# A change to a kernel

A Trainium2 kernel in raw Bass. Each change is traced through the code before it is run; then its result is given, and at the end why.

## The inputs

The reference program's inputs, by name, type and shape:

~~~text
x: float32 [3125, 128]
src: int32 [50000]
dst: int32 [50000]
edge_weight1: float32 [50000, 1]
L1_gnn_W: float32 [128, 128]
L1_gnn_att_src: float32 [4, 32]
L1_gnn_att_dst: float32 [4, 32]
L1_gnn_bias: float32 [128]
L1_gnn_gamma: float32 [128]
L1_gnn_beta: float32 [128]
L2_gnn_W_in: float32 [128, 128]
L2_gnn_b_in: float32 [128]
L2_gnn_Wq: float32 [2, 128, 128]
L2_gnn_bq: float32 [2, 128]
L2_gnn_Wk: float32 [2, 128, 128]
L2_gnn_bk: float32 [2, 128]
L2_gnn_Wv: float32 [2, 128, 128]
L2_gnn_bv: float32 [2, 128]
L2_gnn_We: float32 [2, 1, 128]
L2_gnn_Wskip: float32 [2, 128, 128]
L2_gnn_bskip: float32 [2, 128]
L2_gnn_Wbeta: float32 [2, 384, 1]
L2_gnn_bn_gamma: float32 [2, 128]
L2_gnn_bn_beta: float32 [2, 128]
L3_gnn_Wn: float32 [128, 128]
L3_gnn_bn: float32 [128]
L3_gnn_WQ: float32 [4, 128, 128]
L3_gnn_bQ: float32 [4, 128]
L3_gnn_WK: float32 [4, 128, 128]
L3_gnn_bK: float32 [4, 128]
L3_gnn_WV: float32 [4, 128, 128]
L3_gnn_bV: float32 [4, 128]
L3_gnn_WO: float32 [4, 128, 128]
L3_gnn_bO: float32 [4, 128]
L3_gnn_ln_g: float32 [4, 128]
L3_gnn_ln_b: float32 [4, 128]
L3_gnn_Wout: float32 [128, 128]
L3_gnn_bout: float32 [128]
~~~

## The kernel

This version passes the check below. Parts that the changes do not touch are left out, as marked.

~~~python
from contextlib import ExitStack
import concourse.bass as bass
from concourse import mybir
ALU = mybir.AluOpType
ACT = mybir.ActivationFunctionType
X = mybir.AxisListType.X
F32 = mybir.dt.float32
I32 = mybir.dt.int32
BF16 = mybir.dt.bfloat16
U8 = mybir.dt.uint8
P = 128
D = 128
HEADS = 4
RANKS = 4
RING = 4
RECORDS = 8
GROUP = 5
L1_LAYERS, L2_LAYERS, L3_LAYERS = 1, 2, 4
STEPS = 16
MASKED = 1e30
UNSET = -1e29
# ... lines 22 to 25 left out
RANK_VECTOR_TILES = 12
LN_VECTOR_TILES = 15
class Count:
    def __init__(self, sem, base=0):
        self.sem, self.base, self.n = sem, base, 0
    def did(self, instruction, by=1):
        instruction.then_inc(self.sem, by)
        self.n += by
        return self.n
    def need(self, engine, mark):
        if isinstance(self.base, int) and self.base + mark == 0:
            return
        engine.wait_ge(self.sem, self.base + mark)
def spread(ap, axis, n):
    shape = list(ap.shape)
    return ap.unsqueeze(axis).to_broadcast(shape[:axis] + [n] + shape[axis:])
def program(nc, a, out):
    N = a["x"].shape[0]
    E = a["src"].shape[0]
    T = -(-N // P)
    NP = T * P
    LAST = N - (T - 1) * P
    GROUPS = T // GROUP
# ... lines 49 to 51 left out
    IC = -(-(E // RANKS + T + E // (RANKS * P) + 3 * RECORDS) // P)
    ITEMS = P * IC
    C = D // HEADS
# ... lines 55 to 57 left out
    with ExitStack() as ctx:
        def sb(name, shape, dt=F32):
            return ctx.enter_context(nc.sbuf_tensor(name, shape, dt))
        def sem(name):
            return ctx.enter_context(nc.semaphore(name))
# ... lines 63 to 70 left out
        tables = [nc.dram_tensor(f"table{n}", [NP, w], F32).ap() for n, w in enumerate(row_width)]
        x_all = sb("x_all", [P, T, D])
        h_all = sb("h_all", [P, T, D])
        stage = sb("stage", [P, T * 512])
        acc = sb("acc", [P, T * HEADS * (C + 2)])
        ta = sb("ta", [P, T, D])
        tb = sb("tb", [P, T, D])
        rows = sb("rows", [P, RING, RANKS, 256])
        prod = sb("prod", [P, RANKS, D])
        pv = sb("pv", [P, RING, RANKS, HEADS * (C + 2)])
        slot = sb("slot", [P, RING, SLOT])
        sources = sb("sources", [P, RING, RANKS])
        ident = sb("ident", [P, P])
# ... lines 84 to 89 stand in the diff
        x_id = sb("x_id", [P, T], I32)
        run_max = sb("run_max", [P, T, HEADS])
        qe = sb("qe", [P, T, HEADS])
        s = sb("s", [P, RANKS + 1, HEADS])
        s_w = sb("s_w", [P, RANKS, HEADS])
        mx = sb("mx", [P, HEADS])
# ... lines 96 to 98 left out
        htile = sb("htile", [P, GROUP, D])
        hT = sb("hT", [P, GROUP, D])
        sm = sb("sm", [P, 12, T])
        eps_ln = sb("eps_ln", [P, 1])
        ln_stats = sb("ln_stats", [P, T, 6])
        ln_mv = sb("ln_mv", [P, T, 2])
        left = sb("left", [P, T])
        n_blk = sb("n_blk", [1, 4, T])
        n_blk_i = sb("n_blk_i", [1, 2, T], I32)
# ... lines 108 to 121 left out
        ps = ctx.enter_context(nc.psum_tensor("ps", [P, 8, 512], F32))
# ... lines 123 to 137 left out
        w_in = sb("w_in", [P, 4 * D])
        b_in = sb("b_in", [P, 4 * D])
        w_out = sb("w_out", [P, D])
        v_out = sb("v_out", [P, 3 * D])
# ... lines 142 to 148 left out
        def into_L3(l):
            return into_layer([a[f"L3_gnn_W{k}"][l] for k in ("K", "V", "Q")],
                              [a[f"L3_gnn_b{k}"][l] for k in ("K", "V", "Q")])
# ... lines 152 to 155 left out
        def out_of_L3(l):
            return [(w_out[:, :], a["L3_gnn_WO"][l])] + [
                (v_out[:, k * D:(k + 1) * D], a[f"L3_gnn_{n}"][l].partition_broadcast(P))
                for k, n in enumerate(("bO", "ln_g", "ln_b"))]
        params_in = Count(sem("params_in"))
        loaded = Count(sem("loaded"))
        x_gathered = Count(sem("x_gathered"))
        out_stored = Count(sem("out_stored"))
        stored = Count(sem("stored"))
        scattered = Count(sem("scattered"))
        vector_did = Count(sem("vector_did"))
        scalar_did = Count(sem("scalar_did"))
        tensor_did = Count(sem("tensor_did"))
        pool_did = Count(sem("pool_did"))
        hots_ready, hots_used = sem("hots_ready"), sem("hots_used")
# ... lines 171 to 176 stand in the diff
        scan_gathered = [[sem(f"scan_gathered{j}_{r}") for r in range(RANKS)] for j in range(2)]
        h_copied = sem("h_copied")
        scan_did, scan_free, scan_slots_free = sem("scan_did"), sem("scan_free"), sem("scan_slots_free")
        record_did = sem("record_did")
        sources_loaded = [sem(f"sources_loaded{j}") for j in range(RING)]
        slot_loaded = [sem(f"slot_loaded{j}") for j in range(RING)]
        rows_gathered_in = [[sem(f"rows_gathered{n}_{j}") for j in range(RING)] for n in range(1 + L2_LAYERS + L3_LAYERS)]
        pool_go, sync_go, vector_go, scalar_go = sem("pool_go"), sem("sync_go"), sem("vector_go"), sem("scalar_go")
        step_did = sem("step_did")
        shifted, exp_did, summed, ring_free = sem("shifted"), sem("exp_did"), sem("summed"), sem("ring_free")
        V, A, G, Q = nc.vector, nc.scalar, nc.gpsimd, nc.sync
        def vec_op(ins):
            vector_did.need(V, vector_did.did(ins))
        def act_op(ins):
            scalar_did.need(A, scalar_did.did(ins))
        def tiles(engine, quad):
            word = engine.value_load(tile_row.bitcast(I32)[0:1, bass.ds(quad, 1)], min_val=0, max_val=0x7FFFFFFF)
            return [engine.snap((word >> (8 * j)) & 31).with_bounds(min_val=0, max_val=T - 1) for j in range(4)]
        flat = lambda t3: t3.rearrange("p t d -> p (t d)")
# ... lines 196 to 241 left out
            def _(pool):
                pool_did.did(G.memset(src_e, 0))
                pool_did.did(G.memset(w_e, 0.0))
                pool_did.did(G.memset(dst_e, NULL_KEY))
                pool_did.did(G.iota(iota_i[:, :], [[1, P]], 0, 0))
                pool_did.did(G.iota(part_i[:, :], [[0, 1]], 0, 1))
                pool_did.did(G.memset(onesf[:, :], 1.0))
# ... lines 249 to 263 left out
        with nc.Block() as block:
# ... lines 265 to 279 left out
            def _(pe):
                nc.tensor.matmul(hist, zero_b, zero_b[:, 0:T], start=True, stop=False,
                                 skip_group_check=True).then_inc(hots_used, 2)
                with pe.Fori(0, EC // CHUNK // 2) as q:
                    for b in range(2):
# ... lines 285 to 288 left out
                        mm.then_inc(hots_used, 1)
# ... lines 290 to 292 left out
            def _(pool):
                for k in range(RANKS):
                    pool_did.did(G.tensor_copy(ebs.bitcast(I32)[:, :, k], src_e[:, k:k + EC]))
                    pool_did.did(G.tensor_copy(ebs[:, :, RANKS + k], w_e[:, k:k + EC]))
            @block.sync
            def _(sp):
                pool_did.need(sp, pool_did.n)
                stored.did(sp.dma_start(edge_rows.rearrange("(p e) k -> p (e k)", p=P),
                                        ebs.rearrange("p e k -> p (e k)")), 16)
                stored.need(sp, stored.n)
# ... lines 303 to 311 left out
            def _(pool):
                pool_did.did(G.iota(n_i[:, :], [[P, T]], 0, 1))
            @block.vector
            def _(dve):
                vec_op(V.tensor_copy(cnt, hist))
                pool_did.need(dve, pool_did.n)
                vec_op(V.tensor_copy(n_rev, n_i[:, :]))
                vec_op(V.tensor_scalar(n_rev, n_rev, -1.0, 4095.0, ALU.mult, ALU.add))
                vec_op(V.tensor_scalar(key, cnt, 4095.0, 4096.0, ALU.min, ALU.mult))
                vec_op(V.tensor_tensor(key, key, n_rev, ALU.add))
            @block.tensor
            def _(pe):
                vector_did.need(pe, vector_did.n)
                nc.tensor.matmul(ps[:, 1, 0:T], below[:, :], cnt, start=True, stop=True)
                nc.tensor.matmul(ps[:, 2, 0:T], onesf[:, :], cnt, start=True, stop=True)
                tensor_did.did(nc.tensor.transpose(ps[0:T, 3, 0:P], key, ident[:, :]))
            @block.scalar
            def _(act):
                tensor_did.need(act, tensor_did.n)
                scalar_did.did(A.copy(keyT[:, :], ps[0:T, 3, 0:P]))
            @block.sync
            def _(sp):
                scalar_did.need(sp, scalar_did.n)
                stored.did(sp.dma_start(key_row, keyT[:, :]), 16)
                stored.need(sp, stored.n)
                loaded.did(sp.dma_start(flat(ta[:, :, :]), key_row.rearrange("t p -> (t p)").partition_broadcast(P)), 16)
                loaded.need(sp, loaded.n)
        keys_ready = vector_did.n + 9
        with nc.Block() as block:
            @block.vector
            def _(dve):
# ... lines 343 to 356 left out
                rest = slice(RANK_VECTOR_TILES, T)
# ... lines 358 to 360 left out
            def _(act):
                vector_did.need(act, keys_ready)
                for t in range(RANK_VECTOR_TILES, T):
                    act_op(A.activation(flat(h_all[:, :, :]), flat(ta[:, :, :]), ACT.Sign, bias=sm[:, 5, t:t + 1],
                                        accum_out=pos[:, t:t + 1]))
            @block.gpsimd
            def _(pool):
                for t in range(T):
                    vector_did.need(pool, min(keys_ready + 2 * t + 2, vector_did.n))
                    scattered.did(G.indirect_dma_start(
                        out=ranked, out_offset=bass.IndirectOffsetOnAxis(ap=pos_i[:, t:t + 1], axis=0),
                        in_=rec[:, t, :], in_offset=None), 16)
            @block.sync
            def _(sp):
                scattered.need(sp, scattered.n)
                loaded.did(sp.dma_start(rec[:, :, :], ranked.rearrange("(t p) c -> p t c", p=P)), 16)
                loaded.need(sp, loaded.n)
        def vector_block(*steps):
            with nc.Block() as block:
                @block.vector
                def _(dve):
                    for step in steps:
                        vec_op(step())
# ... lines 384 to 386 left out
                def _(sp):
                    for dst, src in copies:
                        loaded.did(sp.dma_start(dst, src), 16)
                    loaded.need(sp, loaded.n)
# ... lines 391 to 398 left out
            def _(pe):
                tensor_did.did(nc.tensor.transpose(ps[0:T, 0, 0:P], node_deg[:, :], ident[:, :]))
            @block.vector
            def _(dve):
                tensor_did.need(dve, tensor_did.n)
                vec_op(V.tensor_reduce(maxT[:, :], ps[0:T, 0, 0:P], X, ALU.max))
        with nc.Block() as block:
            @block.tensor
            def _(pe):
                tensor_did.did(nc.tensor.transpose(ps[0:1, 1, 0:T], maxT[:, :], ident[0:T, 0:T]))
            @block.vector
            def _(dve):
                tensor_did.need(dve, tensor_did.n)
                row = lambda k: n_blk[:, k, :]
                vec_op(V.tensor_scalar(row(0), ps[0:1, 1, 0:T], float(RANKS - 1), None, ALU.add))
                vec_op(V.tensor_copy(n_blk_i[:, 0, :], row(0)))
                vec_op(V.tensor_scalar(n_blk_i[:, 1, :], n_blk_i[:, 0, :], 2, None, ALU.arith_shift_right))
                vec_op(V.tensor_copy(row(0), n_blk_i[:, 1, :]))
                vec_op(V.tensor_tensor_scan(row(2), onesf[0:1, 0:T], row(0), 0.0, ALU.mult, ALU.add))
                vec_op(V.tensor_tensor(row(1), row(2), row(0), ALU.subtract))
                vec_op(V.memset(row(3), 0.0))
# ... lines 420 to 432 stand in the diff
            @block.gpsimd
            def _(pool):
                pool_did.did(G.iota(item_i[:, :], [[1, IC]], 0, IC))
        with nc.Block() as block:
            @block.tensor
            def _(pe):
                tensor_did.did(nc.tensor.matmul(ps[:, 2, 0:4 * T], onesf[0:1, :], n_blk[:, :, :].rearrange("p k t -> p (k t)"),
                                                start=True, stop=True))
            @block.vector
            def _(dve):
# ... lines 443 to 445 left out
                blocks, before, upto = per_tile[:, 0, :], per_tile[:, 1, :], per_tile[:, 2, :]
# ... lines 447 to 478 left out
            def _(pool):
                for t in range(T):
                    x_gathered.did(G.indirect_dma_start(
                        out=x_all[:, t, :], out_offset=None, in_=a["x"],
                        in_offset=bass.IndirectOffsetOnAxis(ap=x_id[:, t:t + 1], axis=0)), 16)
                x_gathered.need(pool, x_gathered.n)
# ... lines 485 to 495 left out
        def layer_norm(dst, src, relu=False, gamma=None, beta=None, stats_at=None, factors_only=False):
            stats, mean_var, rstd, shift = ln_stats[:, :, :], ln_mv[:, :, :], sm[:, 0, :], sm[:, 1, :]
            with nc.Block() as block:
                @block.vector
                def _(dve):
                    if stats_at is None:
                        for t in range(T):
                            mark = vector_did.did(V.bn_stats(stats[:, t, :], src[:, t, :]))
                        vector_did.need(dve, mark)
                    else:
                        dve.wait_ge(stats_did, stats_at)
                    for t in range(T):
                        mark = vector_did.did(V.bn_aggr(mean_var[:, t, :], stats[:, t, :]))
# ... lines 509 to 532 left out
                def _(act):
# ... lines 534 to 538 left out
                    for t in range(LN_VECTOR_TILES, T):
                        scalar_did.did(A.activation(dst[:, t, :], src[:, t, :], ACT.Relu if relu else ACT.Identity,
                                                    bias=shift[:, t:t + 1], scale=rstd[:, t:t + 1]))
        layer_norm(None, x_all[:, :, :], factors_only=True)
        TW = row_width[0]
        table_rows = stage[:, 0:T * TW].rearrange("p (t d) -> p t d", d=TW)
        y2_all = sb("y2_all", [P, T])
        index_of = sb("index_of", [P, RECORDS], I32)
        record = sb("record", [P, RECORDS, SLOT])
        with nc.Block() as block:
# ... lines 549 to 560 stand in the diff
                    sp.sem_inc(record_stored[j], 16)
        with nc.Block() as block:
            @block.scalar
            def _(act):
                for t in range(T):
                    scalar_did.did(A.activation(h_all[:, t, :], x_all[:, t, :], ACT.Relu, bias=sm[:, 1, t:t + 1],
# ... lines 567 to 575 left out
            def _(dve):
                vec_op(V.memset(table_rows[:, :, D + 1:TW], 0.0))
                n = dve.value_load(counts[0:1, 1:2], min_val=1, max_val=ITEMS // RECORDS - 2)
                with dve.Fori(0, n) as q:
                    tile_of = tiles(dve, q * 2) + tiles(dve, q * 2 + 1)
                    for j in range(RECORDS):
# ... lines 582 to 586 left out
                        rest = left[:, bass.ds(t, 1)]
# ... lines 588 to 595 left out
            def _(pool):
                n = pool.value_load(counts[0:1, 1:2], min_val=1, max_val=ITEMS // RECORDS - 2)
                with pool.Fori(0, n) as q:
                    for j in range(RECORDS):
                        pool.wait_ge(record_did, q * (5 * RECORDS) + (5 * j + 2))
                        pool.sem_inc(pool_go, 1)
                        G.indirect_dma_start(
                            out=record[:, j, 0:2 * RANKS], out_offset=None, in_=edge_rows,
                            in_offset=bass.IndirectOffsetOnAxis(ap=index_of[:, j:j + 1], axis=0)
                        ).then_inc(record_gathered[j], 16)
            @block.sync
            def _(sp):
# ... lines 608 to 614 left out
                for j in range(RECORDS):
                    sp.wait_ge(record_stored[j], n * 16 + 16)
                    sp.sem_inc(sync_go, 1)
        projections, groups_added = [0], [0]
        ln_flat = ln_stats[:, :, :].rearrange("p t k -> p (t k)")
        def project(src, weight, bias, dst_of, cols, table=None, width=0, afterwards=(), plus=None,
                    dst=None, stats=False):
            added = groups_added[0]
            groups_added[0] += GROUPS if plus is not None else 0
            base = projections[0] * T
            projections[0] += 1
            with nc.Block() as block:
                @block.scalar
                def _(act):
                    with act.Fori(0, T // GROUP) as q:
                        A.copy(htile[:, :, :].rearrange("p k d -> p (k d)"),
                               src[:, bass.ds(q * (GROUP * D), GROUP * D)]).then_inc(staged_tile, 1)
                        act.wait_ge(transposed, q + (base // GROUP + 1))
                        act.wait_ge(projected, q * GROUP + (base + 1))
                        hT_flat = hT[:, :, :].rearrange("p k d -> p (k d)")
                        A.copy(hT_flat[:, 0:4 * D], ps[:, 5, :])
                        A.copy(hT_flat[:, 4 * D:GROUP * D], ps[:, 6, 0:D]).then_inc(turned, 1)
                @block.tensor
                def _(pe):
                    with pe.Fori(0, T // GROUP) as q:
                        pe.wait_ge(staged_tile, q + (base // GROUP + 1))
                        for k in range(GROUP):
                            mm = nc.tensor.transpose(ps[:, 5 + k // 4, (k % 4) * D:(k % 4) * D + D], htile[:, k, :], ident[:, :])
                        mm.then_inc(transposed, 1)
                        pe.wait_ge(turned, q + (base // GROUP + 1))
                        for k in range(GROUP):
                            pe.wait_ge(evacuated, q * GROUP + (base + k + 1))
# ... lines 647 to 649 left out
                def _(dve):
                    with dve.Fori(0, T // GROUP) as q:
                        for k in range(GROUP):
                            dve.wait_ge(projected, q * GROUP + (base + k + 2))
# ... lines 654 to 659 left out
                        if plus is not None:
                            group = bass.ds(q * (GROUP * D), GROUP * D)
                            dve.wait_ge(evacuated, q * GROUP + (base + 2 * GROUP))
                            V.tensor_tensor(plus[:, group], plus[:, group], dst[:, group], ALU.add).then_inc(group_added, 1)
                            if stats:
                                dve.wait_ge(group_added, q + (added + 1))
                                for k in range(GROUP):
                                    V.bn_stats(ln_flat[:, bass.ds(q * (GROUP * 6) + k * 6, 6)],
                                               plus[:, bass.ds(q * (GROUP * D) + k * D, D)]).then_inc(stats_did, 1)
                    for n, step in enumerate(afterwards):
                        if n == 0:
                            dve.wait_ge(evacuated, base + GROUP + T)
# ... lines 672 to 682 left out
                elif table is not None:
                    @block.gpsimd
                    def _(pool):
                        for t in range(T):
                            pool.wait_ge(evacuated, base + GROUP + t + 1)
                            scattered.did(G.indirect_dma_start(
                                out=table, out_offset=bass.IndirectOffsetOnAxis(ap=node_id[:, t:t + 1], axis=0),
                                in_=stage[:, t * width:t * width + table.shape[1]], in_offset=None), 16)
                        scattered.need(pool, scattered.n)
        def scatter(table, width, meanwhile=()):
            with nc.Block() as block:
                @block.vector
                def _(dve):
                    for step in meanwhile:
                        vec_op(step())
                @block.gpsimd
                def _(pool):
                    for t in range(T):
                        scattered.did(G.indirect_dma_start(
                            out=table, out_offset=bass.IndirectOffsetOnAxis(ap=node_id[:, t:t + 1], axis=0),
                            in_=stage[:, t * width:t * width + table.shape[1]], in_offset=None), 16)
                    scattered.need(pool, scattered.n)
# ... lines 705 to 726 left out
        STEP = MESSAGES + RANKS * 26
        scatter(tables[0], TW, (lambda: V.memset(u_all, 0.0), lambda: V.memset(state[:, :], 0.0)))
        with nc.Block() as block:
            @block.sync
            def _(sp):
                n = sp.value_load(counts[0:1, 2:3], min_val=2, max_val=ITEMS // 2 - 1)
                with sp.Fori(0, n) as q:
                    for j in range(2):
                        sp.wait_ge(scan_slots_free, q * 2 + (j + 1))
                        sp.sem_inc(sync_go, 1)
# ... lines 737 to 741 left out
            def _(pool):
                n = pool.value_load(counts[0:1, 2:3], min_val=2, max_val=ITEMS // 2 - 1)
                with pool.Fori(0, n) as q:
                    for j in range(2):
                        pool.wait_ge(scan_slots_in[j], q * (16 * GROUP) + 16 * GROUP)
                        for r in range(RANKS):
                            pool.wait_ge(scan_free, q * (2 * RANKS) + (j * RANKS + r + 1))
                            pool.sem_inc(pool_go, 1)
# ... lines 750 to 765 left out
            def _(dve):
# ... lines 767 to 769 left out
                class Messages:
                    def __init__(self, j, pair, g):
                        self.j, self.pair, self.part = j, pair, 0
                        self.y2 = spread(y2_all[:, bass.ds(g * GROUP, GROUP)], 1, RANKS)
                    def next(self, did):
# ... lines 775 to 828 left out
                        elif part == 13:
                            V.memset(e_t3[:, 0, 0:1], 0.0).then_inc(scan_slots_free, 1)
                        self.mark = did.n
                def totals(j, g, base, ahead):
# ... lines 833 to 843 left out
                    dve.wait_ge(scan_did, base)
                    m_u, m_st, m_t2 = 0, 0, 0
                    for r in range(RANKS):
# ... lines 847 to 901 left out
                        V.memset(r_hu[:, 0:1], 0.0).then_inc(scan_free, 1)
# ... lines 903 to 918 left out
                with dve.Fori(0, n) as q:
                    base = dve.snap(q * (2 * STEP) + (ready + STEP))
# ... lines 921 to 933 left out
            def _(dve):
                vec_op(V.tensor_tensor(ta[:, :, :], total_v, h_all[:, :, :], ALU.mult))
                vec_op(V.tensor_reduce(k5, ta[:, :, :], X, ALU.add))
                vec_op(V.tensor_scalar(k4, node_deg[:, :], 1.0, None, ALU.max))
                vec_op(V.reciprocal(k4, k4))
            @block.scalar
            def _(act):
                for t in range(T):
                    scalar_did.did(A.activation(tb[:, t, :], total_v[:, t, :], ACT.Square, accum_out=k6[:, t:t + 1]))
                scalar_did.need(act, scalar_did.n)
                scalar_did.did(A.activation(nrm, k6, ACT.Sqrt))
# ... lines 945 to 964 left out
            def _(act):
                scalar_did.did(A.activation(k1, k1, ACT.Ln))
# ... lines 967 to 974 left out
            def _(act):
                scalar_did.did(A.activation(k1, k1, ACT.Tanh))
        vector_block(
# ... lines 978 to 990 left out
            lambda: V.tensor_tensor(k5, k5, k1, ALU.mult),
            lambda: V.tensor_scalar(k2, y2_all[:, :], -1.0, 1.0, ALU.mult, ALU.add),
            lambda: V.tensor_tensor(k2, k2, k1, ALU.mult),
            lambda: V.tensor_tensor(k2, k2, ratio, ALU.mult),
            lambda: V.tensor_tensor(ta[:, :, :], h_all[:, :, :], spread(k5, 2, D), ALU.mult),
            lambda: V.tensor_tensor(x_all[:, :, :], x_all[:, :, :], ta[:, :, :], ALU.add),
# ... lines 997 to 1003 stand in the diff
            Ch = D // heads
            extra = 2 if kind == "weighted" else 1
            W = heads * (Ch + extra)
# ... lines 1007 to 1012 stand in the diff
                    for dst, src in loads:
                        params_in.did(sp.dma_start(dst, src), 16)
                    n = sp.value_load(counts[0:1, 0:1], min_val=2, max_val=ITEMS // RING - 2)
                    before = sp.snap(n * phase)
                    steps_before = sp.snap(n * (phase * RING * STEPS) + (phase * STEPS + 1))
                    with sp.Fori(0, n) as q:
                        for j in range(RING):
                            item = slots[bass.ds(q * RING + j, 1), :, :].rearrange("o p k -> p (o k)")
                            sp.wait_ge(step_did, steps_before + q * (RING * STEPS) + (j * STEPS + 1))
                            sp.dma_start(sources[:, j, :], item[:, 0:RANKS]).then_inc(sources_loaded[j], 16)
                            sp.wait_ge(ring_free, before * RING + q * RING + (j + 1))
                            sp.dma_start(slot[:, j, RANKS:3 * RANKS], item[:, RANKS:3 * RANKS]).then_inc(slot_loaded[j], 16)
                    params_in.need(sp, params_in.n)
                @block.gpsimd
# ... lines 1027 to 1033 stand in the diff
                            pool.sem_inc(pool_go, 1)
                            for r in range(RANKS):
                                G.indirect_dma_start(
# ... lines 1037 to 1063 stand in the diff
                    before = dve.snap(n * phase)
                    steps_before = dve.snap(n * (phase * RING * STEPS) + ((phase + RING) * STEPS + 1))
                    def scale_sums(did, t, j):
                        sums = acc[:, bass.ds(t * (HEADS * (C + 2)), W)].rearrange("p (h c) -> p h c", h=heads)
                        return did.did(V.tensor_tensor(sums, sums, spread(alpha[:, j, 0:heads], 2, Ch + extra), ALU.mult))
                    def add_item(did, t, j, scaled, last=False):
                        sums = acc[:, bass.ds(t * (HEADS * (C + 2)), W)]
                        did.need(dve, scaled)
                        did.did(V.tensor_tensor(sums, sums, ps[:, j % 2, 0:W], ALU.add), by=STEPS - did.n if last else 1)
                    def step(quad, k, t, t_old=None):
                        first = t_old is None
                        did = Count(step_did, dve.snap(steps_before + quad * (RING * STEPS) + k * STEPS))
                        number = dve.snap(before * RING + quad * RING)
                        def op(ins):
                            did.need(dve, did.did(ins))
                        SM, S, NM = s[:, :, 0:heads], s[:, 0:RANKS, 0:heads], new_max[:, 0:heads]
                        state_m = run_max[:, :, :].rearrange("p t h -> p (t h)")[:, bass.ds(t * HEADS, heads)]
                        row = rows[:, k, :, :]
                        dve.wait_ge(step_did, did.base)
                        dve.wait_ge(rows_gathered[k], quad * (16 * RANKS) + 16 * RANKS)
                        dve.wait_ge(slot_loaded[k], (before + quad) * 16 + 16)
# ... lines 1085 to 1111 left out
                        V.tensor_tensor(dif[:, k, :, 0:heads], SM, spread(NM, 1, RANKS + 1), ALU.subtract).then_inc(shifted, 1)
                        did.did(V.tensor_tensor(state_m, NM, NM, ALU.max))
                        if not first:
                            dve.wait_ge(summed, number + k)
# ... lines 1116 to 1122 left out
                                        spread(out4[:, :, :, Ch], 3, Ch), ALU.mult).then_inc(ring_free, 1)
                        if not first:
                            add_item(did, t_old, (k - 1) % RING, scaled, last=True)
                        else:
                            V.memset(mx[:, 0:1], 0.0).then_inc(step_did, STEPS - did.n)
                    here = tiles(dve, 0)
# ... lines 1129 to 1146 stand in the diff
            Ch = D // heads
            view = acc[:, :].rearrange("p (t w) -> p t w", t=T)[:, :, 0:heads * (Ch + extra)]
            return view.rearrange("p t (h c) -> p t h c", h=heads)
        def add_to_x(what):
            vector_block(lambda: V.tensor_tensor(x_all[:, :, :], x_all[:, :, :], what, ALU.add))
        clear_sums = (lambda: V.memset(acc[:, :], 0.0),
                      lambda: V.memset(run_max[:, :, :], UNSET))
        def node_sum(src):
            with nc.Block() as block:
                @block.tensor
                def _(pe):
                    nc.tensor.matmul(ps[:, 0, 0:D], valid[:, :], src[:, T - 1, :], start=True, stop=False)
                    with pe.Fori(0, GROUPS - 1) as q:
                        for k in range(GROUP):
                            nc.tensor.matmul(ps[:, 0, 0:D], onesf[:, :], flat(src)[:, bass.ds(q * (GROUP * D) + k * D, D)],
                                             start=False, stop=False)
# ... lines 1163 to 1168 stand in the diff
        hw = table_rows[:, :, 0:D]
        a_src = table_rows[:, :, D:TW]
        sums = sums_of(HEADS, 1)
        vector_block(
            lambda: V.tensor_tensor(ta[:, :, :], hw, spread(vec["att_src"][:, :], 1, T), ALU.mult),
            lambda: V.tensor_reduce(a_src, heads_of(ta[:, :, :]), X, ALU.add))
        scatter(tables[1], TW, (
            lambda: V.tensor_tensor(ta[:, :, :], hw, spread(vec["att_dst"][:, :], 1, T), ALU.mult),
# ... lines 1177 to 1193 left out
        a_tile = lambda t: flat(ta[:, :, :])[:, bass.ds(t * D, D)]
# ... lines 1195 to 1197 left out
        sums = sums_of(HEADS, 2)
        for l in range(L2_LAYERS):
# ... lines 1200 to 1206 left out
            project(flat(h_all[:, :, :]), w_in[:, :], b_in[:, :],
                    lambda t: stage[:, bass.ds(t * W2, W2)], W2, table=tables[2 + l], width=W2,
                    afterwards=clear_sums + (
# ... lines 1210 to 1229 left out
                def _(act):
                    scalar_did.did(A.activation(gate, gate, ACT.Exp, scale=-1.0))
# ... lines 1232 to 1245 left out
                def _(act):
                    scalar_did.did(A.activation(col[:, 3, :], ps[:, 0, 0:D], ACT.Sqrt, bias=eps_ln[:, 0:1], scale=1.0 / N))
            vector_block(
                lambda: V.reciprocal(col[:, 3, :], col[:, 3, :]),
                lambda: V.tensor_tensor(col[:, 3, :], col[:, 3, :], v_gate[:, l, 3 * D:4 * D], ALU.mult),
                lambda: V.tensor_tensor(ta[:, :, :], ta[:, :, :], spread(col[:, 3, :], 1, T), ALU.mult),
                lambda: V.tensor_tensor(ta[:, :, :], ta[:, :, :], spread(v_gate[:, l, 4 * D:5 * D], 1, T), ALU.add),
                lambda: V.scalar_tensor_tensor(out=h_all[:, :, :], in0=ta[:, :, :], scalar=0.0, in1=h_all[:, :, :],
                                               op0=ALU.max, op1=ALU.add))
# ... lines 1255 to 1276 stand in the diff
    f"L2_gnn_{n}" for n in ("W_in", "b_in", "Wq", "bq", "Wk", "bk", "Wv", "bv", "We", "Wskip", "bskip", "Wbeta",
                            "bn_gamma", "bn_beta")] + [
    f"L3_gnn_{n}" for n in ("Wn", "bn", "WQ", "bQ", "WK", "bK", "WV", "bV", "WO", "bO", "ln_g", "ln_b", "Wout", "bout")]
def kernel(**inputs):
    import numpy as _np
    import concourse.bacc as _bacc
# ... lines 1283 to 1290 left out
    shape = tuple(inputs["x"].shape)
# ... lines 1292 to 1295 left out
~~~

## The check

Each version is built for the chip and then run in the instruction-level simulator with its race detector on. The run must end, and the outputs must be finite and agree with the reference within bounds. A version can fail by a data race, a semaphore race, a deadlock, NaN or inf, wrong values, a read of memory that it has not written, or a refusal by the build. The simulator fills memory that was never written with NaN and refuses most reads of bytes that still belong to an earlier tile. The race detector takes semaphore waits and drains, with what follows from them, as order. Queue order serves between TensorE's matmuls and transposes, except in the row-tile case below; on another engine it does not order a compute instruction's write after an earlier compute instruction's read, whatever the distance. It also counts as data races, when nothing orders them, two engines on one PSUM bank and 32-partition quadrant, reads included; two matmuls from different row tiles of one tiling mode into one bank and quadrant; and two Pool instructions in which different Q7 cores both read or both write the same 16 partitions, the cores being counted from each operand's start partition. A wait on an engine's compute instruction covers its earlier compute instructions. Most reads of SBUF or PSUM bytes last written under another tensor's name are refused, padding included.

## Change 1, to the kernel above

~~~diff
--- before.py
+++ after.py
@@ -84,6 +84,7 @@
         onesf = sb("onesf", [P, P])
         tile_row = sb("tile_row", [1, ITEMS], U8)
         counts = sb("counts", [1, 4], I32)
+        quads = sb("quads", [1, GROUPS + 1], I32)
         node_id = sb("node_id", [P, T], I32)
         node_start = sb("node_start", [P, T])
         node_deg = sb("node_deg", [P, T])
@@ -171,6 +172,7 @@
         transposed, turned, staged_tile = sem("transposed"), sem("turned"), sem("staged_tile")
         projected, evacuated, group_added = sem("projected"), sem("evacuated"), sem("group_added")
         stats_did = sem("stats_did")
+        finish_vector, finish_scalar, finish_tensor = sem("finish_vector"), sem("finish_scalar"), sem("finish_tensor")
         record_stored = [sem(f"record_stored{j}") for j in range(RECORDS)]
         record_gathered = [sem(f"record_gathered{j}") for j in range(RECORDS)]
         scan_slots_in = [sem(f"scan_slots_in{j}") for j in range(2)]
@@ -420,13 +422,17 @@
                 vec_op(V.tensor_reduce(n_blk[:, 3, 0:GROUPS], row(0).rearrange("p (g k) -> p g k", k=GROUP), X, ALU.max))
                 vec_op(V.tensor_tensor_scan(n_blk[:, 3, GROUPS:2 * GROUPS], onesf[0:1, 0:GROUPS],
                                             n_blk[:, 3, 0:GROUPS], 0.0, ALU.mult, ALU.add))
-                vec_op(V.tensor_copy(n_blk_i[:, 0, 0:1], n_blk[:, 2, T - 1:T]))
-                vec_op(V.tensor_scalar(n_blk_i[:, 0, 1:2], n_blk[:, 2, T - 1:T], float(RING - 1), None, ALU.add))
+                vec_op(V.tensor_copy(n_blk_i[:, 0, 0:GROUPS], row(2).rearrange("p (g k) -> p g k", k=GROUP)[:, :, GROUP - 1]))
+                vec_op(V.tensor_scalar(quads[:, 1:GROUPS + 1], n_blk_i[:, 0, 0:GROUPS], 2, None, ALU.arith_shift_right))
+                vec_op(V.tensor_scalar(quads[:, 1:GROUPS + 1], quads[:, 1:GROUPS + 1], 1.0, None, ALU.add))
+                vec_op(V.memset(quads[:, 0:1], 1))
+                for g in range(GROUPS):
+                    vec_op(V.scalar_tensor_tensor(out=quads[:, g + 1:g + 2], in0=quads[:, g:g + 1], scalar=1.0,
+                                                  in1=quads[:, g + 1:g + 2], op0=ALU.add, op1=ALU.max))
+                vec_op(V.tensor_copy(counts[:, 0:1], quads[:, GROUPS:GROUPS + 1]))
+                vec_op(V.tensor_scalar(n_blk_i[:, 0, 0:1], counts[:, 0:1], 1.0, None, ALU.add))
                 vec_op(V.tensor_scalar(n_blk_i[:, 0, 2:3], n_blk[:, 3, 2 * GROUPS - 1:2 * GROUPS], 1.0, None, ALU.add))
-                vec_op(V.tensor_scalar(counts[:, 0:1], n_blk_i[:, 0, 1:2], 2, None, ALU.arith_shift_right))
-                vec_op(V.tensor_scalar(counts[:, 1:2], n_blk_i[:, 0, 0:1], 3, None, ALU.arith_shift_right))
-                vec_op(V.tensor_scalar(counts[:, 0:1], counts[:, 0:1], 2.0, None, ALU.max))
-                vec_op(V.tensor_scalar(counts[:, 1:2], counts[:, 1:2], 1.0, None, ALU.add))
+                vec_op(V.tensor_scalar(counts[:, 1:2], n_blk_i[:, 0, 0:1], 1, None, ALU.arith_shift_right))
                 vec_op(V.tensor_scalar(counts[:, 2:3], n_blk_i[:, 0, 2:3], 1, None, ALU.arith_shift_right))
                 vec_op(V.tensor_scalar(counts[:, 2:3], counts[:, 2:3], 2.0, None, ALU.max))
                 vec_op(V.tensor_scalar(counts[:, 3:4], counts[:, 2:3], -1.0, None, ALU.add))
@@ -549,12 +555,16 @@
             @block.vector
             def _(dve):
                 for first, credit in ((record_did, 1), (scan_did, 1), (step_did, RING * STEPS + 1), (ring_free, RING),
-                                      (scan_free, 2 * RANKS), (scan_slots_free, 2)):
+                                      (scan_free, 2 * RANKS), (scan_slots_free, 2), (finish_vector, 1)):
                     V.sem_inc(first, credit)
             @block.tensor
             def _(pe):
                 nc.tensor.sem_inc(evacuated, GROUP)
                 nc.tensor.sem_inc(projected, 1)
+                nc.tensor.sem_inc(finish_tensor, 1)
+            @block.scalar
+            def _(act):
+                A.sem_inc(finish_scalar, 1)
             @block.sync
             def _(sp):
                 for j in range(RECORDS):
@@ -997,7 +1007,7 @@
             lambda: V.tensor_tensor(ta[:, :, :], total_v, spread(k2, 2, D), ALU.mult),
             lambda: V.tensor_tensor(x_all[:, :, :], x_all[:, :, :], ta[:, :, :], ALU.add))
         phase_no = [0]
-        def attention(table, width, heads, kind, loads, att_dst=None):
+        def attention(table, width, heads, kind, loads, att_dst=None, finish=None):
             phase = phase_no[0]
             phase_no[0] += 1
             rows_gathered = rows_gathered_in[phase]
@@ -1007,6 +1017,19 @@
             value0 = 0 if kind == "added" else D
             scale = 1.0 if kind == "added" else float(Ch) ** -0.5
             q_col = 2 * D
+            def over_quads(engine, n, quad, end, first=0):
+                if finish is None:
+                    with engine.Fori(first, n) as q:
+                        quad(q)
+                    return
+                if first == 0:
+                    quad(0)
+                with engine.Fori(0, GROUPS) as g:
+                    low = engine.value_load(quads[0:1, bass.ds(g, 1)], min_val=1, max_val=ITEMS // RING - 3)
+                    high = engine.value_load(quads[0:1, bass.ds(g + 1, 1)], min_val=2, max_val=ITEMS // RING - 2)
+                    with engine.Fori(low, high) as q:
+                        quad(q)
+                    end(g, high)
             with nc.Block() as block:
                 @block.sync
                 def _(sp):
@@ -1027,7 +1050,7 @@
                 def _(pool):
                     n = pool.value_load(counts[0:1, 0:1], min_val=2, max_val=ITEMS // RING - 2)
                     before = pool.snap(n * phase)
-                    with pool.Fori(0, n) as q:
+                    def quad(q):
                         for j in range(RING):
                             pool.wait_ge(sources_loaded[j], before * 16 + q * 16 + 16)
                             pool.wait_ge(ring_free, before * RING + q * RING + (j + 1))
@@ -1037,27 +1060,35 @@
                                     out=rows[:, j, r, 0:table.shape[1]], out_offset=None, in_=table,
                                     in_offset=bass.IndirectOffsetOnAxis(ap=sources[:, j, r:r + 1].bitcast(I32), axis=0)
                                 ).then_inc(rows_gathered[j], 16)
+                    with pool.Fori(0, n) as q:
+                        quad(q)
+                    if finish is not None:
+                        for g in range(GROUPS):
+                            finish.scatter(pool, g)
+                        finish.wait_scattered(pool)
                 @block.scalar
                 def _(act):
                     n = act.value_load(counts[0:1, 0:1], min_val=2, max_val=ITEMS // RING - 2)
                     before = act.snap(n * phase)
-                    with act.Fori(0, n) as q:
+                    def quad(q):
                         for j in range(RING):
                             act.wait_ge(shifted, before * RING + q * RING + (j + 1))
                             weights = pv[:, j, :, 0:W].rearrange("p r (h c) -> p r h c", h=heads)[:, :, :, Ch]
                             A.activation(weights, dif[:, j, 0:RANKS, 0:heads], ACT.Exp)
                             A.activation(alpha[:, j, 0:heads], dif[:, j, RANKS, 0:heads], ACT.Exp).then_inc(exp_did, 1)
+                    over_quads(act, n, quad, lambda g, high: finish.scalar(g))
                 @block.tensor
                 def _(pe):
                     n = pe.value_load(counts[0:1, 0:1], min_val=2, max_val=ITEMS // RING - 2)
                     before = pe.snap(n * phase)
-                    with pe.Fori(0, n) as q:
+                    def quad(q):
                         for j in range(RING):
                             pe.wait_ge(ring_free, before * RING + q * RING + (RING + j + 1))
                             for r in range(RANKS):
                                 mm = nc.tensor.matmul(ps[:, j % 2, 0:W], ident[:, :], pv[:, j, r, 0:W],
                                                       start=(r == 0), stop=(r == RANKS - 1))
                             mm.then_inc(summed, 1)
+                    over_quads(pe, n, quad, lambda g, high: finish.tensor(g))
                 @block.vector
                 def _(dve):
                     n = dve.value_load(counts[0:1, 0:1], min_val=2, max_val=ITEMS // RING - 2)
@@ -1129,18 +1160,23 @@
                     step(0, 0, here[0])
                     for k in range(1, RING):
                         step(0, k, here[k], here[k - 1])
-                    with dve.Fori(1, n) as q:
+                    def quad(q):
                         t_before = tiles(dve, q - 1)[RING - 1]
                         here = tiles(dve, q)
                         step(q, 0, here[0], t_before)
                         for k in range(1, RING):
                             step(q, k, here[k], here[k - 1])
+                    def end(g, high):
+                        dve.wait_ge(step_did, dve.snap(steps_before + high * (RING * STEPS)))
+                        finish.vector(g)
+                    over_quads(dve, n, quad, end, first=1)
                     did = Count(step_did, dve.snap(steps_before + n * (RING * STEPS)))
-                    t = tiles(dve, n - 1)[RING - 1]
-                    dve.wait_ge(step_did, did.base)
-                    dve.wait_ge(summed, dve.snap((before + n) * RING))
-                    add_item(did, t, RING - 1, scale_sums(did, t, RING - 1))
-                    did.need(dve, did.n)
+                    if finish is None:
+                        t = tiles(dve, n - 1)[RING - 1]
+                        dve.wait_ge(step_did, did.base)
+                        dve.wait_ge(summed, dve.snap((before + n) * RING))
+                        add_item(did, t, RING - 1, scale_sums(did, t, RING - 1))
+                        did.need(dve, did.n)
                     V.memset(mx[:, 0:1], 0.0).then_inc(step_did, STEPS - did.n)
         heads_of = lambda t3: t3.rearrange("p t (h c) -> p t h c", h=HEADS)
         def sums_of(heads, extra):
@@ -1163,6 +1199,120 @@
                     for t in range(T - GROUP, T - 1):
                         mm = nc.tensor.matmul(ps[:, 0, 0:D], onesf[:, :], src[:, t, :], start=False, stop=(t == T - 2))
                     tensor_did.did(mm)
+        zero_col = sb("zero_col", [P, 1])
+        group_x = sb("group_x", [P, GROUP, D])
+        finished = [0]
+        class Finish:
+            VECTOR, SCALAR, TENSOR = 34, 4, 8
+            def __init__(self, width, table, sums_flat, mark):
+                self.width, self.table, self.mark = width, table, mark
+                self.base, self.last = finished[0], table is None
+                finished[0] += GROUPS
+                self.scattered_before = scattered.n
+            def starts(self, engine, g):
+                return [engine.snap(g * n + (self.base * n + 1)) if not isinstance(g, int) else (g + self.base) * n + 1
+                        for n in (self.VECTOR, self.SCALAR, self.TENSOR)]
+            def vector(self, g):
+                dve = nc.vector
+                v0, s0, t0 = self.starts(dve, g)
+                did = Count(finish_vector, v0)
+                W = HEADS * (C + 2)
+                group_sums = acc[:, bass.ds(g * (GROUP * W), GROUP * W)]
+                rest = group_sums.rearrange("p (k w) -> p k w", k=GROUP)
+                h_group = flat(h_all[:, :, :])[:, bass.ds(g * (GROUP * D), GROUP * D)].rearrange("p (k d) -> p k d", k=GROUP)
+                den, rstd, shift = sm[:, 0, 0:GROUP], sm[:, 1, 0:GROUP], sm[:, 2, 0:GROUP]
+                def op(ins):
+                    did.need(dve, did.did(ins))
+                dve.wait_ge(finish_vector, v0)
+                params_in.need(dve, self.mark)
+                op(V.tensor_scalar(den, rest[:, :, D], 1e-30, None, ALU.max))
+                op(V.reciprocal(den, den))
+                op(V.tensor_tensor(htile[:, :, :], rest[:, :, 0:D], spread(den, 2, D), ALU.mult))
+                dve.wait_ge(finish_tensor, t0 + 2)
+                did.did(V.tensor_tensor(group_x[:, 0:4, :], ps[:, 2, :].rearrange("p (k d) -> p k d", d=D),
+                                        spread(v_out[:, 0:D], 1, 4), ALU.add))
+                op(V.tensor_tensor(group_x[:, 4, :], ps[:, 3, 0:D], v_out[:, 0:D], ALU.add))
+                op(V.tensor_tensor(group_x[:, :, :], group_x[:, :, :], h_group, ALU.add))
+                for k in range(GROUP):
+                    did.did(V.bn_stats(ln_stats[:, k, :], group_x[:, k, :]))
+                did.need(dve, did.n)
+                V.sem_inc(vector_go, 1)
+                for k in range(GROUP):
+                    did.did(V.bn_aggr(ln_mv[:, k, :], ln_stats[:, k, :]))
+                dve.wait_ge(finish_scalar, s0 + 2)
+                op(V.reciprocal(rstd, rstd))
+                op(V.scalar_tensor_tensor(out=shift, in0=ln_mv[:, 0:GROUP, 0], scalar=-1.0, in1=rstd, op0=ALU.mult, op1=ALU.mult))
+                for k in range(GROUP):
+                    did.did(V.tensor_scalar(group_x[:, k, :], group_x[:, k, :], rstd[:, k:k + 1], shift[:, k:k + 1],
+                                            ALU.mult, ALU.add))
+                did.need(dve, did.n)
+                op(V.tensor_tensor(group_x[:, :, :], group_x[:, :, :], spread(v_out[:, D:2 * D], 1, GROUP), ALU.mult))
+                op(V.tensor_tensor(htile[:, :, :], group_x[:, :, :], spread(v_out[:, 2 * D:3 * D], 1, GROUP), ALU.add))
+                assert did.n == 25
+                if not self.last:
+                    did.did(V.tensor_scalar(group_sums, zero_col[:, 0:1].to_broadcast([P, GROUP * W]), 0.0, None, ALU.add))
+                    did.did(V.tensor_scalar(run_max[:, :, :].rearrange("p t h -> p (t h)")[:, bass.ds(g * (GROUP * HEADS), GROUP * HEADS)],
+                                            zero_col[:, 0:1].to_broadcast([P, GROUP * HEADS]), UNSET, None, ALU.add))
+                    for k in range(GROUP):
+                        dve.wait_ge(finish_tensor, t0 + (4 + k))
+                        did.did(V.tensor_tensor(stage[:, bass.ds(g * (GROUP * self.width) + k * self.width, self.width)],
+                                                ps[:, self.BANKS[k], 0:self.width], b_in[:, 0:self.width], ALU.add))
+                dve.wait_ge(finish_scalar, s0 + 3)
+                did.did(V.memset(den[:, 0:1], 0.0), by=self.VECTOR - did.n)
+            BANKS = (2, 3, 4, 7, 5)
+            def scalar(self, g):
+                act = nc.scalar
+                v0, s0, t0 = self.starts(act, g)
+                hT_flat = hT[:, :, :].rearrange("p k d -> p (k d)")
+                def turn(inc):
+                    A.copy(hT_flat[:, 0:4 * D], ps[:, 5, :])
+                    A.copy(hT_flat[:, 4 * D:GROUP * D], ps[:, 6, 0:D]).then_inc(finish_scalar, inc)
+                act.wait_ge(finish_tensor, t0 + 1)
+                turn(1)
+                act.wait_ge(finish_vector, v0 + 16)
+                A.activation(sm[:, 1, 0:GROUP], ln_mv[:, 0:GROUP, 1], ACT.Sqrt, bias=eps_ln[:, 0:1]).then_inc(finish_scalar, 1)
+                act.wait_ge(finish_vector, v0 + 25)
+                act.sem_inc(scalar_go, 1)
+                A.copy(flat(h_all[:, :, :])[:, bass.ds(g * (GROUP * D), GROUP * D)], htile[:, :, :].rearrange("p k d -> p (k d)")
+                       ).then_inc(finish_scalar, 1 if not self.last else 2)
+                if not self.last:
+                    act.wait_ge(finish_tensor, t0 + 3)
+                    turn(1)
+            def tensor(self, g):
+                pe = nc.tensor
+                v0, s0, t0 = self.starts(pe, g)
+                def transposes():
+                    for k in range(GROUP):
+                        mm = nc.tensor.transpose(ps[:, 5 + k // 4, (k % 4) * D:(k % 4) * D + D], htile[:, k, :], ident[:, :])
+                    mm.then_inc(finish_tensor, 1)
+                params_in.need(pe, self.mark)
+                pe.wait_ge(finish_vector, v0 + 3)
+                transposes()
+                pe.wait_ge(finish_scalar, s0 + 1)
+                for k in range(GROUP):
+                    mm = nc.tensor.matmul(ps[:, 2 + k // 4, (k % 4) * D:(k % 4) * D + D], hT[:, k, :], w_out[:, :],
+                                          start=True, stop=True)
+                mm.then_inc(finish_tensor, 1 if not self.last else self.TENSOR - 1)
+                if not self.last:
+                    pe.wait_ge(finish_vector, v0 + 25)
+                    transposes()
+                    pe.wait_ge(finish_scalar, s0 + 4)
+                    for k in range(GROUP):
+                        nc.tensor.matmul(ps[:, self.BANKS[k], 0:self.width], hT[:, k, :], w_in[:, 0:self.width],
+                                         start=True, stop=True).then_inc(finish_tensor, 1)
+            def scatter(self, pool, g):
+                if self.last:
+                    return
+                v0, s0, t0 = self.starts(pool, g)
+                for k in range(GROUP):
+                    t = g * GROUP + k
+                    pool.wait_ge(finish_vector, v0 + 27 + k + 1)
+                    scattered.did(G.indirect_dma_start(
+                        out=self.table, out_offset=bass.IndirectOffsetOnAxis(ap=node_id[:, t:t + 1], axis=0),
+                        in_=stage[:, t * self.width:t * self.width + self.table.shape[1]], in_offset=None), 16)
+            def wait_scattered(self, pool):
+                if not self.last:
+                    scattered.need(pool, scattered.n)
         layer_norm(h_all[:, :, :], x_all[:, :, :], relu=True)
         project(flat(h_all[:, :, :]), w["L1"][:, :], None, lambda t: stage[:, bass.ds(t * TW, D)], D)
         att_d = sb("att_d", [P, T, HEADS])
@@ -1255,22 +1405,16 @@
         add_to_x(h_all[:, :, :])
         layer_norm(h_all[:, :, :], x_all[:, :, :], relu=True)
         project(flat(h_all[:, :, :]), w["Wn"][:, :], vec["bn"][:, :], h_tile, D)
-        sums = sums_of(1, 1)
+        W3 = 3 * D
+        first_table = 2 + L2_LAYERS
+        project(flat(h_all[:, :, :]), w_in[:, 0:W3], b_in[:, 0:W3], lambda t: stage[:, bass.ds(t * W3, W3)], W3,
+                table=tables[first_table], width=W3,
+                afterwards=clear_sums + (lambda: V.memset(zero_col[:, :], 0.0),))
         for l in range(L3_LAYERS):
-            W3 = 3 * D
-            n_table = 2 + L2_LAYERS + l
-            project(flat(h_all[:, :, :]), w_in[:, 0:3 * D], b_in[:, 0:3 * D],
-                    lambda t: stage[:, bass.ds(t * W3, W3)], W3, table=tables[n_table], width=W3,
-                    afterwards=clear_sums)
-            attention(tables[n_table], W3, 1, "plain", out_of_L3(l) + (into_L3(l + 1) if l + 1 < L3_LAYERS else []))
-            vector_block(
-                lambda: V.tensor_scalar(sm[:, 0, :], sums[:, :, 0, D], 1e-30, None, ALU.max),
-                lambda: V.reciprocal(sm[:, 0, :], sm[:, 0, :]),
-                lambda: V.tensor_tensor(ta[:, :, :], sums[:, :, 0, 0:D], spread(sm[:, 0, :], 2, D), ALU.mult))
-            project(flat(ta[:, :, :]), w_out[:, :], v_out[:, 0:D], a_tile, D,
-                    plus=flat(h_all[:, :, :]), dst=flat(ta[:, :, :]), stats=True)
-            layer_norm(h_all[:, :, :], h_all[:, :, :], gamma=v_out[:, D:2 * D], beta=v_out[:, 2 * D:3 * D],
-                       stats_at=(l + 1) * T)
+            last = l + 1 == L3_LAYERS
+            loads = out_of_L3(l) + ([] if last else into_L3(l + 1))
+            end = Finish(W3, None if last else tables[first_table + l + 1], None, params_in.n + 16 * len(loads))
+            attention(tables[first_table + l], W3, 1, "plain", loads, finish=end)
         project(flat(h_all[:, :, :]), w["Wout"][:, :], vec["bout"][:, :], a_tile, D, table=out,
                 plus=flat(x_all[:, :, :]), dst=flat(ta[:, :, :]))
 _INS = ["x", "src", "dst", "edge_weight1"] + [f"L1_gnn_{n}" for n in ("W", "att_src", "att_dst", "bias", "gamma", "beta")] + [
~~~

### Trace

1. The diff, in order.
 - `quads` [1, GROUPS+1] I32 and three semaphores `finish_*` are added.
 - The counts code fills `quads`, and derives `counts[0]` and `counts[1]` from it.
 - A credit of 1 is given to each `finish_*`.
 - `attention` gains `finish` and `over_quads`. Pool, ACT, PE and DVE bodies become `quad(q)`, those of ACT, PE and DVE with per-group ends.
 - The DVE tail add is skipped when `finish` is given.
 - `zero_col`, `group_x` and class `Finish` are new. They touch acc, run_max, htile, hT, sm, ln_stats, ln_mv, stage, h_all and PSUM banks 2 to 7.
 - The L3 loop drops its per-layer project, vector_block and layer_norm.

2. Quad bounds. With U the inclusive item total of a group, `quads[g+1] = max(quads[g]+1, (U>>2)+1)` and `quads[0]` is 1. For U=10, high is 3. Quads 0 to 2 step items 0 to 11, and each step adds the preceding item, so items 0 to 10 are added. Item U-1=9 is in. In general 4·high-2 = 4·floor(U/4)+2 ≥ U-1. The one pending item, 4·high-1, is at least U, so it belongs to a later group or is padding. Every inner loop has low < high, so no trip count is zero.

3. Records. Does the record pass still cover 4n items? `counts[1] = (n+1)>>1`, times 8: n=3 gives 16 ≥ 12, n=4 gives 16 ≥ 16. It covers them. The int32 ops have the kinds already used on `counts`; `scalar_tensor_tensor` takes two inputs on partition 0. Each is a `vec_op`, so each waits. `quads` is written in a setup block and first loaded in later blocks.

4. DVE counts. In `Finish.vector`: 3 ops; 4, 5, 6 for `group_x`; bn_stats 7 to 11; bn_aggr 12 to 16; 17 and 18; tensor_scalar 19 to 23; 24 and 25. Then 26 and 27 clear, 28 to 32 fill stage, and the last memset adds 2, reaching 34. In the last layer it adds 9 to 25, also 34.
 ACT: turn 1, Sqrt 1, copy 1, turn 1 make 4; last layer 1+1+2.
 PE: 1+1+1+5 make 8; last layer 1+7. Bases advance by `finished[0] += GROUPS`, and the credit of 1 matches the `+1` in `starts`. Each semaphore is raised by one engine only, so no wait can be met by a mixture.

5. Cross-engine order, group 0, v0=s0=t0=1. PE waits v=4 (htile written), transposes, t=2. ACT waits t=2, turns, s=2. PE waits s=2, multiplies into banks 2 and 3, t=3. DVE waits `t0 + 2`=3. ACT waits v=17 (bn_aggr done), Sqrt, s=3; DVE waits 3. ACT waits v=26, copies h_all, s=4. PE waits 26, transposes, t=4; ACT waits `t0 + 3`=4, turns, s=5; PE waits 5, then matmuls give t=5 to 9. DVE waits `t0 + (4 + k)`=5 to 9. Nothing waits backward, and the next group starts at v=35, t=9, s=5.

6. Is there a cycle with the quads? PE reaches `finish.tensor(g)` after waiting for ring_free of quad high-1, which step(high-1, 3) increments before DVE enters `end`. ACT needs `shifted` of the same steps. Pool's gathers run ahead under ring_free, its scatters come after all quads, and no other engine waits for them inside the block. It closes.

7. PSUM. Banks 0 and 1 stay with the attention sums. Can bank 5, reused as `BANKS[4]`, collide? PE writes it after s0+4, when ACT's second turn is done. DVE reads it at t0+8, and the next transposes wait for v0'+3, which follows that read because DVE first waits v0'. Banks 2 and 3: DVE's reads are ops 4 and 5, PE's second writes wait for v0+25. While DVE reads bank 2, PE may write bank 3, a different bank. Projection width 384 fits 512 columns. Every matmul has start=True and a single term. The Trainium skill's PSUM page says that start clears written-bits and not data, so four column ranges in one bank hold.

8. SBUF reuse.
 - htile: op 25 overwrites what PE transposed, after t0+2. Op 3 of the next group follows ACT's copy (`finish_scalar, s0 + 3`) and, in non-last layers, t0+8. In the last layer no second transpose reads it.
 - hT: the second turn waits t0+3, a transpose queued after the matmuls that read the first hT. The wait covers earlier ones, and PE's own wait on s0+1 orders the two turns.
 - `sm[:, 1]`: Sqrt of the next group waits v0'+16, after all DVE reads of rstd.
 - group_x, ln_stats, ln_mv: each rewrite follows a DVE wait on a later count. Ops 4 and 5 are not separated but touch different rows, and op 5's wait covers both.

9. Stage, acc and run_max. Does filling `stage` for group g overwrite queries still needed? `end` waits for all steps through quad high-1, and later items belong to later groups. The padding's tile value is in left-out lines; the last group in any case ends after every quad. The clear of `group_sums` spans 5·136 columns, whole tiles, after ops 1 to 3 read them. The pool scatter waits `v0 + 27 + k + 1`=v0+28+k, exactly the stage write of tile k, into a different table from the one being gathered. `wait_scattered` ends it before the next block gathers.

10. The dropped tail. Without the last add, `did.n` is 0, so the memset increments step_did by 16, keeping phase·STEPS. Its write to `mx` follows `end`'s wait on steps_before + n·64. The unread sum in bank 1 is overwritten later by PE itself. pv of that item is read by PE before `finish.tensor`, which DVE waits on. This closes.

11. Parameters. `mark` is `params_in.n + 16 * len(loads)` taken before the call, equal to the total after this block's loads. DVE and PE both wait for it before w_out, v_out, w_in or b_in. Earlier readers of w_in sit in the previous block. In `Finish`, b_in of layer l+1 is used with w_in of l+1, as needed. DVE's `b_in` read comes after `params_in.need`.

12. Values. The chain is acc/den, product with WO, bO, plus h, then mean and variance, 1/sqrt(var+eps), gamma, beta: what the removed blocks computed. `zero_col` is set in the first project's `afterwards`, before any use. `stats_did` loses its only printed user, so its absolute marks cannot drift. SBUF growth is about 2.6 KiB. Semaphores grow by 3.

13. Python paths. `quad(0)` with an int only adds constants to snapped expressions. DVE uses `first=1` after running quad 0 itself, and `tiles(dve, q - 1)` has q ≥ 1 from min_val=1. Register pressure in nested loops cannot be judged from printed lines.

14. Weighing. No fault was found. The riskiest new access is the rewriting of `stage` and the clearing of acc for a group while attention still runs; `dve.wait_ge(step_did, dve.snap(steps_before + high * (RING * STEPS)))` with the U>>2 plus 1 bound closes it. The forecast is a pass, with residual doubt over registers and the left-out lines.

Verdict before the run: it passes the check (chance of passing: 79 in 100).

### Result

The version passed the check.

## Why change 1 passed

A near version failed with a data race:

~~~text
RaceCondition: Single-core race (core 0)
WRITE(table5) without proper synchronization with prior op WRITE(table5) that updates scattered to 2416, but this WRITE only waited on scattered >= 2400. Both are SDMA packets (numbered per (queue, engine) ring, over the whole run, in the order their producers registered them): prior is packet #2392 on SWDGE queue 0 (qPoolDynamic) engine 0; current is packet #2396 on SWDGE queue 0 (qPoolDynamic) engine 3: different SDMA engines of one queue, and nothing but a waited semaphore orders packets across engines. Remedy: wait the earlier DMA's semaphore before issuing the later one, or keep every pac [cut]
[cut]
~~~

From that version to this one (the hunks that bear on the fault; 2 others are left out):

~~~diff
--- before.py
+++ after.py
@@ -1317,5 +1310,5 @@
                     scattered.did(G.indirect_dma_start(
                         out=self.table, out_offset=bass.IndirectOffsetOnAxis(ap=node_id[:, t:t + 1], axis=0),
-                        in_=stage[:, t * self.width:(t + 1) * self.width], in_offset=None), 16)
+                        in_=stage[:, t * self.width:t * self.width + self.table.shape[1]], in_offset=None), 16)
             def wait_scattered(self, pool):
                 if not self.last:
~~~

The near version broke at the source slice of `Finish.scatter`. `stage` holds W3 = 3·D = 384 columns per tile, but only the leading part belongs in the table: queries sit from `q_col = 2 * D`. The gather fills `rows[:, j, r, 0:table.shape[1]]`, and `rows` is declared 256 wide, so `table.shape[1]` is at most 256. The line that keeps the scatter right is `in_=stage[:, t * self.width:t * self.width + self.table.shape[1]]`.

The near version used `stage[:, t * self.width:(t + 1) * self.width]`. Each indexed row then carried 384 values and ran past its own row into the next. Scatters of different tiles therefore wrote the same bytes of `table5`. Nothing separates two scatters, because Pool waits only on `finish_vector` between them and on `scattered` at the end. This fits the message: WRITE against WRITE of `table5`, 2416 against a wait on 2400, on SWDGE engines 0 and 3. The message does not name the instructions. At table width the written rows are disjoint and need no order.

The rule is in the message and in the Trainium skill's DMA page: sharing a queue does not order DMAs on different SDMA engines; a waited semaphore does.

The trace in hindsight. The forecast was right. Steps 4, 5 and 9 decide the handshake: the counts recount to 34, 4 and 8, and the scatter's `v0 + 27 + k + 1` is the stage write of tile k.

The trace's gap is in step 9, which orders the scatter after that write but never compares its source width with the table's row, the place where the near version broke.

Step 9's padding tile rested on left-out lines, and step 13 left register pressure open. The result settles that the version builds and that padding did no visible harm in this run. A run on a chip is not run.

To carry over. When a scatter into table rows is moved into new code, compare the per-row source width with the table's row width: an overrun makes otherwise disjoint, unordered DMAs write the same bytes.
